# A change to a kernel

A Trainium2 kernel in raw Bass. Each change is traced through the code before it is run; then its result is given, and at the end why.

## The inputs

From the reference program:

~~~python
kernel_name = 'mk_decoder_preln_d1_seqx_r8_4970b2'
~~~

The reference program's inputs, by name, type and shape:

~~~text
x: float32 [4, 256, 256]
ctx_1024: float32 [4, 256, 128]
L0_attn_Wq: float32 [2048, 256]
L0_attn_Wk: float32 [512, 256]
L0_attn_Wv: float32 [512, 256]
L0_attn_Wo: float32 [256, 2048]
L0_xattn_in_proj_w: float32 [256, 128]
L0_xattn_conv_w: float32 [256, 4]
L0_xattn_conv_b: float32 [256]
L0_xattn_x_proj_w: float32 [40, 256]
L0_xattn_dt_proj_w: float32 [256, 8]
L0_xattn_dt_proj_b: float32 [256]
L0_xattn_A_log: float32 [256, 16]
L0_xattn_D: float32 [256]
L0_ffn_wq_gate: int32 [704, 256]
L0_ffn_s_gate: float32 [704]
L0_ffn_wq_up: int32 [704, 256]
L0_ffn_s_up: float32 [704]
L0_ffn_wq_down: int32 [256, 704]
L0_ffn_s_down: float32 [256]
~~~

## The kernel

This version passes the check below. Parts that the changes do not touch are left out, as marked.

~~~python
from contextlib import ExitStack
import numpy as np
import concourse.bass as bass
from concourse import mybir
F32 = mybir.dt.float32
BF16 = mybir.dt.bfloat16
I32 = mybir.dt.int32
ALU = mybir.AluOpType
ACT = mybir.ActivationFunctionType
AX = mybir.AxisListType
P = 128
B, S, HID = 4, 256, 256
H, KVH, HD = 32, 8, 64
GRP = H // KVH
TB = S // P
KT = HID // P
UNITS = B * KVH
ROT = (GRP + 1) * HD
QKC = ROT + HD
GC = (GRP + 2) * HD
NS = 16
DM = 128
DI = 256
EB = DI // P
DC = 4
DR = 8
XR = DR + 2 * NS
L = B * S
HF = 704
HT = -(-HF // P)
HP = [min(P, HF - P * i) for i in range(HT)]
EPS = 1e-5
ZERO_POINT = 128.0
MASKED = -3.0e38
LAG = 4
LAST_SCANS = [1, 2, 2, 2, 2, 2, 1, 0]
NPAR = DC + 3 + NS
def decoder_layer(nc, x, ctx_t, wqkv_t, wo_t, cos_t, sin_t, inproj_t, ssm_par, xproj_t, dtproj_t,
                  wgate_t, wup_t, wdown_t, s_gate, s_up, s_down, bc_scratch, out):
    ctx = ExitStack()
    with ctx:
        def sb(name, shape, dt=F32):
            return ctx.enter_context(nc.sbuf_tensor(name, shape, dt))
        def sem(name):
            return ctx.enter_context(nc.semaphore(name))
        wqkv = sb("wqkv", [P, KT, KVH, GC])
        wo = sb("wo", [P, H // 2, HID])
        wgu_i = sb("wgu_i", [P, 2, KT, HF], I32)
        wgu = wgu_i[:].bitcast(F32)
        wdn_i = sb("wdn_i", [P, HT, HID], I32)
        wdn = wdn_i[:].bitcast(F32)
        sgu = sb("sgu", [P, 2, HT])
        sdn = sb("sdn", [P, HID])
        cos_s = sb("cos_s", [P, TB, ROT])
        sin_s = sb("sin_s", [P, TB, ROT])
# ... lines 56 to 100 left out
        xdbl = attn_t[:].rearrange("p a s -> p (a s)")[0:XR, 3 * L:4 * L]
        flat_n = qkn[:].rearrange("p r t n -> p (r t n)")
        flat_t = qkt[:].rearrange("p r k s -> p (r k s)")
        sz = flat_n[:, 0:TB * HID].rearrange("p (t n) -> p t n", t=TB)
        gz = flat_n[:, TB * HID:2 * TB * HID].rearrange("p (t n) -> p t n", t=TB)
        xh2 = flat_t[:, 0:TB * HID].rearrange("p (t n) -> p t n", t=TB)
        xh2_t = flat_t[:, TB * HID:2 * TB * HID].rearrange("p (k n) -> p k n", k=KT)
        gate = ropec[:].rearrange("p t n -> p (t n)")[:, 0:2 * S].rearrange("p (r s) -> p r s", r=2)
        hid_t = prob1[:].rearrange("p a b s -> p (a b s)")[:, 0:HT * S].rearrange(
            "p (h s) -> p h s", h=HT)
        ps_s = ctx.enter_context(nc.psum_tensor("ps_s", [P, 3, 512], F32))
        ps_r = ctx.enter_context(nc.psum_tensor("ps_r", [P, 2, 512], F32))
        ps_p = ctx.enter_context(nc.psum_tensor("ps_p", [P, 2, 512], F32))
        ps_o = ctx.enter_context(nc.psum_tensor("ps_o", [P, 512], F32))
        x_in, ssm_in, wqkv_in, tab_in, wo_in, ffn_in = (
            sem(n) for n in ("x_in", "ssm_in", "wqkv_in", "tab_in", "wo_in", "ffn_in"))
        wqkv_in2, ctx_in, par_in = sem("wqkv_in2"), sem("ctx_in"), sem("par_in")
        bc_out, bc_in0, bc_in1, out_done = (sem(n) for n in ("bc_out", "bc_in0", "bc_in1", "out_done"))
        bc_in = [bc_in0, bc_in1]
        consts = sem("consts")
        ln_stat, ln_rstd, ln_x = sem("ln_stat"), sem("ln_rstd"), sem("ln_x")
        xt_ps, xt_sb, xt_ready = sem("xt_ps"), sem("xt_sb"), sem("xt_ready")
        v_chain, p_chain = sem("v_chain"), sem("p_chain")
# ... lines 124 to 135 left out
        wo_done = sem("wo_done")
# ... lines 137 to 156 left out
        gt_ps, x2_done, st2_done, r2_done = sem("gt_ps"), sem("x2_done"), sem("st2_done"), sem("r2_done")
        xh2_done, x2t_ps, x2t_sb = sem("xh2_done"), sem("x2t_ps"), sem("x2t_sb")
        bn2_done = sem("bn2_done")
        gu_ps, gate_done, hid_done = sem("gu_ps"), sem("gate_done"), sem("hid_done")
        dn_ps, res_done = sem("dn_ps"), sem("res_done")
        wq_done = sem("wq_done")
        LAST = B - 1
        def scans(b, g):
            if g < 0:
                return [(b, g - LAG)]
            if isinstance(b, int) and b == LAST:
                at = sum(LAST_SCANS[:g]) - LAG
                return [(b, at + i) for i in range(LAST_SCANS[g])]
            return [(b, g - LAG)] if not isinstance(b, int) or b * KVH + g >= LAG else []
# ... lines 171 to 173 left out
        def _(sp):
            sp.dma_start(xs[:], x.rearrange("(t p) n -> p t n", p=P)).then_inc(x_in, 16)
            sp.dma_start(xproj[:], xproj_t.rearrange("(e p) n -> p e n", p=P)).then_inc(ssm_in, 16)
            sp.dma_start(dtproj[:], dtproj_t).then_inc(ssm_in, 16)
            w = wqkv_t.rearrange("(k p) g n -> p k g n", p=P)
            sp.dma_start(wqkv[:, :, 0:2, :], w[:, :, 0:2, :]).then_inc(wqkv_in, 16)
            sp.dma_start(cos_s[:], cos_t.rearrange("(t p) n -> p t n", p=P)).then_inc(tab_in, 16)
            sp.dma_start(sin_s[:], sin_t.rearrange("(t p) n -> p t n", p=P)).then_inc(tab_in, 16)
            sp.dma_start(wqkv[:, :, 2:KVH, :], w[:, :, 2:KVH, :]).then_inc(wqkv_in2, 16)
            sp.wait_ge(xdbl_sb, 2)
            sp.dma_start(bc_scratch, xdbl[DR:XR, :]).then_inc(bc_out, 16)
            sp.wait_ge(bc_out, 16)
            def load_bc(n):
                for c in range(2):
                    sp.dma_start(bc[:, n, c, :], bc_scratch[c * NS + n:c * NS + n + 1, :].to_broadcast([P, L])
                                 ).then_inc(bc_in[n], 16)
            load_bc(0)
            sp.dma_start(wo[:], wo_t.rearrange("(k p) n -> p k n", p=P)).then_inc(wo_in, 16)
            for i, w in enumerate((wgate_t, wup_t)):
                sp.dma_start(wgu_i[:, i, :, :], w.rearrange("(k p) n -> p k n", p=P)).then_inc(ffn_in, 16)
            full = P * (HT - 1)
            sp.dma_start(wdn_i[:, 0:HT - 1, :], wdown_t[0:full, :].rearrange("(k p) n -> p k n", p=P)
                         ).then_inc(ffn_in, 16)
            sp.dma_start(wdn_i[0:HP[-1], HT - 1, :], wdown_t[full:HF, :]).then_inc(ffn_in, 16)
            for i, s in enumerate((s_gate, s_up)):
                with nc.allow_non_contiguous_dma(reason="704 scales, once"):
                    sp.dma_start(sgu[:, i, 0:HT - 1], s[0:full].rearrange("(k p) -> p k", p=P)
                                 ).then_inc(ffn_in, 16)
                    sp.dma_start(sgu[0:HP[-1], i, HT - 1:HT], s[full:HF].rearrange("(p k) -> p k", k=1)
                                 ).then_inc(ffn_in, 16)
            sp.dma_start(sdn[:], s_down.rearrange("(a n) -> a n", a=1).to_broadcast([P, HID])
                         ).then_inc(ffn_in, 16)
            sp.wait_ge(ssm_ready, 5)
            load_bc(1)
            with sp.Fori(0, NS // 2 - 1) as j:
                for k in range(2):
                    sp.wait_ge(hc_done, j * 4 + 2 * k + 2)
                    for c in range(2):
                        sp.dma_start(bc[:, k, c, :],
                                     bc_scratch[bass.ds(j * 2 + (c * NS + k + 2), 1), :].to_broadcast([P, L])
                                     ).then_inc(bc_in[k], 16)
            with sp.Fori(0, B) as b:
                sp.wait_ge(res_done, b + 1)
                sp.dma_start(out[bass.ds(b, 1), :, :].rearrange("b (t p) n -> p (b t) n", p=P),
                             x1[:, bass.ds(b * TB, TB), :]).then_inc(out_done, 16)
            sp.wait_ge(out_done, 16 * B)
        @block.gpsimd
        def _(pool):
# ... lines 222 to 227 left out
            nc.gpsimd.memset(conv_in[:, :, :, 0:DC - 1], 0.0).then_inc(consts, 1)
            pool.wait_ge(consts, 6)
            for m in (ident, ident_b):
                nc.gpsimd.affine_select(out=m[:], in_=m[:], compare_op=ALU.not_equal, fill=1.0, base=0,
                                        pattern=[[-1, P]], channel_multiplier=1).then_inc(consts, 1)
            m0 = mask_diag[:].rearrange("p (h k) -> p h k", h=GRP)
            nc.gpsimd.affine_select(out=m0, in_=m0, compare_op=ALU.is_ge, fill=MASKED, base=0,
                                    pattern=[[0, GRP], [-1, P]], channel_multiplier=1).then_inc(consts, 1)
            pool.wait_ge(ln_stat, B * TB)
            nc.gpsimd.tensor_scalar(rstd[:], mv[:, :, 1], EPS, 1.0, ALU.add, ALU.mult).then_inc(p_chain, 1)
            pool.wait_ge(p_chain, 1)
            nc.gpsimd.tensor_tensor(rstd[:], rstd[:], half[:], ALU.pow).then_inc(ln_rstd, 1)
            by_batch = lambda v: v.rearrange("p (b s) -> p b s", b=B)
            acc, tap = by_batch(du[:, 1, :]), by_batch(y[:, 1, :])
            pool.wait_ge(par_in, 16)
            pool.wait_ge(inp_sb, 2 * EB)
            nc.gpsimd.tensor_scalar(acc, conv_in[:, 1, :, 0:S], par[:, 1, 0:1], par[:, 1, DC:DC + 1],
                                    ALU.mult, ALU.add).then_inc(conv_done1, 1)
            for j in range(1, DC):
                if j > 1:
                    pool.wait_ge(conv_done1, 2 * j - 1)
                nc.gpsimd.tensor_scalar(tap, conv_in[:, 1, :, j:j + S], par[:, 1, j:j + 1], 1.0,
                                        ALU.mult, ALU.mult).then_inc(conv_done1, 1)
                pool.wait_ge(conv_done1, 2 * j)
                nc.gpsimd.tensor_tensor(acc, acc, tap, ALU.add).then_inc(conv_done1, 1)
            nc.gpsimd.memset(rsum[:], 0.0).then_inc(state_free, 1)
            nc.gpsimd.memset(rinv[:], 0.0).then_inc(state_free, 1)
            def add_rope(b, g):
                u = mulof(b, KVH) + g
                for t in range(TB):
                    pool.wait_ge(rope_mul, u * 4 + 2 * (t + 1))
                    if t == 0 and not (isinstance(b, int) and 8 * b + g < 2):
                        pool.wait_ge(qkt_done, u * 2 - 2)
                    o = qkn[:, g % 2, t, :]
                    nc.gpsimd.tensor_tensor(o[:, 0:ROT], ropec[:, t, :], ropes[:, t, :], ALU.add
                                            ).then_inc(rope_add, 1)
                    nc.gpsimd.tensor_tensor(o[:, ROT:QKC], ropec[:, t, ROT - HD:], ropes[:, t, ROT - HD:],
                                            ALU.add).then_inc(rope_add, 1)
            def normalise(b, g):
                u = mulof(b, KVH) + g
                pool.wait_ge(consts, 9)
                pool.wait_ge(rinv_done, u + 1)
                for h in range(GRP):
                    nc.gpsimd.tensor_scalar(prob0[:, g % 2, h, :], prob0[:, g % 2, h, :],
                                            rinv[:, g % 2, h:h + 1], 1.0, ALU.mult, ALU.mult
                                            ).then_inc(norm_done, 1)
                for h in range(GRP):
                    nc.gpsimd.tensor_scalar(prob1[:, g % 2, h, :], prob1[:, g % 2, h, :],
                                            rinv[:, g % 2, GRP + h:GRP + h + 1], 1.0, ALU.mult, ALU.mult
                                            ).then_inc(norm_done, 1)
            def add_y(b, g):
                u = mulof(b, KVH) + g
                pool.wait_ge(hc_done, u + 1)
                pool.wait_ge(state_free, u + 1)
                nc.gpsimd.tensor_tensor(y[:, g % 2, :], y[:, g % 2, :], state[:, g % 2, :], ALU.add
                                        ).then_inc(state_free, 1)
            add_rope(0, 0)
            add_rope(0, 1)
            normalise(0, 0)
            def x1_rstd(lo, hi, step):
                r = rstd1[:, lo * TB:hi * TB]
                pool.wait_ge(st1_done, hi * TB)
                nc.gpsimd.tensor_scalar(r, mv1[:, lo * TB:hi * TB, 1], EPS, 1.0, ALU.add, ALU.mult
                                        ).then_inc(p_chain, 1)
                pool.wait_ge(p_chain, step)
                nc.gpsimd.tensor_tensor(r, r, half[:, lo * TB:hi * TB], ALU.pow).then_inc(r1_done, 1)
            def batch(b, first, last):
                for g in range(KVH):
                    if not (last and g + 2 >= KVH):
                        add_rope(b, g + 2)
                    if not (first and g == 0):
                        for v in scans(b, g - 1):
                            add_y(*v)
                    if not (last and g + 1 >= KVH):
                        normalise(b, g + 1)
                    if last and g == 2:
                        x1_rstd(0, LAST, 2)
            batch(0, True, False)
            with pool.Fori(1, LAST) as b:
                batch(b, False, False)
            batch(LAST, False, True)
            def ffn_rstd(b):
                pool.wait_ge(st2_done, mulof(b, TB) + TB)
                nc.gpsimd.tensor_tensor(rstd2[:], mv2[:, :, 1], eps[:], ALU.add).then_inc(p_chain, 1)
                pool.wait_ge(p_chain, b + (4 if not isinstance(b, int) else 3))
                nc.gpsimd.tensor_tensor(rstd2[:], rstd2[:], half[:, 0:TB], ALU.pow).then_inc(r2_done, 1)
            ffn_rstd(0)
            x1_rstd(LAST, B, 4)
            with pool.Fori(1, B) as b:
                ffn_rstd(b)
        @block.scalar
        def _(act):
            def copy_qkt(b, g):
                u = mulof(b, KVH) + g
                slot = g - 2
                for t in range(TB):
                    act.wait_ge(qkt_done, u * 2 + t + 1)
                    bank = (5 * slot + 3 + t) % 2
                    nc.scalar.activation(qkt[:, g % 2, :, t * P:(t + 1) * P],
                                         ps_r[:, bank, 0:3 * P].rearrange("p (k s) -> p k s", k=3), ACT.Copy
                                         ).then_inc(qkt_copied, 1)
            def exps(b, g, part):
                u = mulof(b, KVH) + g
                act.wait_ge(nmax_done, u * 3 + 3 - part)
                r = g % 2
                for k in range(GRP if part == 0 else 2):
# ... lines 334 to 340 left out
            def copy_pt(b, g, fill):
                u = mulof(b, KVH) + g
                act.wait_ge(pt_done, u * 3 + fill + 1)
                nc.scalar.activation(pt[:, fill, :], ps_r[:, (5 * g + fill) % 2, :], ACT.Copy
                                     ).then_inc(pt_act, 1)
            def copy_attn(b, g):
                u = mulof(b, KVH) + g
                act.wait_ge(pv_done, u + 1)
                if g == 0 and not (isinstance(b, int) and b == 0):
                    act.wait_ge(wo_done, b + 1)
                nc.scalar.activation(attn_t[:, 2 * g:2 * g + 2, :],
                                     ps_o[:].rearrange("p (k s) -> p k s", k=2), ACT.Copy
                                     ).then_inc(attn_copied, 1)
            def decays(b, g):
                u = mulof(b, KVH) + g
                n = b * (KVH // 2) + g // 2
                act.wait_ge(decay_free, u + 1)
                nc.scalar.activation(
                    decay[:, g % 2, :].rearrange("p (b s) -> p b s", b=B)[:, :, 1:],
                    delta[:, g % 2, :].rearrange("p (b s) -> p b s", b=B)[:, :, 1:],
                    ACT.Exp, scale=a_neg[:, g % 2, bass.ds(n, 1)]).then_inc(decay_done, 1)
# ... lines 362 to 365 left out
            act.sem_inc(attn_copied, 1)
            act.wait_ge(consts, 6)
            for i in range(2 * EB):
                e, h = divmod(i, 2)
# ... lines 370 to 390 left out
            def prepare_scan(g):
                for e in range(EB):
                    if g == 0:
                        act.wait_ge(dt_v, 2 * (e + 1))
                        nc.scalar.activation(decay[:, e, :], delta[:, e, :], ACT.Abs).then_inc(sp_e, 1)
                        act.wait_ge(sp_e, 2 * e + 1)
                        nc.scalar.activation(decay[:, e, :], decay[:, e, :], ACT.Exp, scale=-1.0
                                             ).then_inc(sp_e, 1)
                    elif g == 1:
                        act.wait_ge(sp_w, e + 1)
                        nc.scalar.activation(y[:, e, :], state[:, e, :], ACT.Ln).then_inc(sp_l, 1)
                if g == LAG - 1:
                    act.wait_ge(ssm_ready, 5)
            act.wait_ge(bc_out, 16)
            def batch(b, first, last):
                for g in range(KVH):
                    copy_pt(b, g, 0)
                    nxt = not (last and g + 1 >= KVH)
                    if nxt:
                        exps(b, g + 1, 2)
                    copy_pt(b, g, 2)
                    if nxt:
                        exps(b, g + 1, 1)
                        exps(b, g + 1, 0)
                    if not (last and g + 2 >= KVH):
                        copy_qkt(b, g + 2)
                    copy_attn(b, g)
                    if first and g < LAG:
                        prepare_scan(g)
                    if last:
                        for v in scans(b, g + 1) if g + 1 < KVH else []:
                            decays(*v)
                        if g == KVH - 2:
                            act.wait_ge(r1_done, 2)
                            silu_z(0)
                    elif not first or g + 1 >= LAG:
                        decays(b, g + 1 - LAG)
            def silu_z(b):
                if not (isinstance(b, int) and b == 0):
                    act.wait_ge(gz_done, b)
                for t in range(TB):
                    nc.scalar.activation(sz[:, t, :], x1[:, bass.ds(b * TB + t, 1), :], ACT.Silu,
                                         bias=nmr1[:, bass.ds(b * TB + t, 1)],
                                         scale=rstd1[:, bass.ds(b * TB + t, 1)]).then_inc(sz_done, 1)
            def copy_x2t(b):
                act.wait_ge(x2t_ps, b + 1)
                nc.scalar.activation(xh2_t, ps_r[:, 1, :].rearrange("p (k s) -> p k s", k=KT),
                                     ACT.Copy).then_inc(x2t_sb, 1)
            def gates(b):
                for i in range(HT):
                    act.wait_ge(gu_ps, b * HT + i + 1)
                    if not (isinstance(b, int) and b == 0 and i < 2):
                        act.wait_ge(hid_done, b * HT + i - 1)
                    m = HP[i]
                    nc.scalar.activation(gate[0:m, i % 2, :], ps_s[0:m, i % 3, 0:S], ACT.Silu,
                                         scale=sgu[0:m, 0, i:i + 1]).then_inc(gate_done, 1)
            def ffn(b, last):
                if not last:
                    silu_z(b + 1)
                gates(b)
                if not last:
                    copy_x2t(b + 1)
            batch(0, True, False)
            with act.Fori(1, LAST) as b:
                batch(b, False, False)
            batch(LAST, False, True)
            copy_x2t(0)
            act.wait_ge(ffn_in, 16 * 9)
            ffn(0, False)
            act.wait_ge(r1_done, 4)
            with act.Fori(1, LAST) as b:
                ffn(b, False)
            ffn(LAST, True)
        @block.vector
        def _(dve):
            chain = [0]
            def then(ins):
                chain[0] += 1
                ins.then_inc(v_chain, 1)
                dve.wait_ge(v_chain, chain[0])
# ... lines 471 to 481 left out
            for i in range(B * TB):
                nc.vector.tensor_scalar(x1[:, i, :], xs[:, i, :], mv[:, i, 0:1], rstd[:, i:i + 1],
                                        ALU.subtract, ALU.mult).then_inc(ln_x, 1)
            dve.wait_ge(xt_sb, 1)
            nc.vector.tensor_copy(xt[:], xt_all[:, :, 0:S]).then_inc(xt_ready, 1)
            def rope(b, g):
                u = mulof(b, KVH) + g
                for t in range(TB):
# ... lines 490 to 492 left out
                    q = ps_p[:, t, 0:ROT]
                    nc.vector.tensor_tensor(ropec[:, t, :], q, cos_s[:, t, :], ALU.mult).then_inc(rope_mul, 1)
                    swapped = q.rearrange("p (h two d) -> p h two d", two=2, d=HD // 2)[:, :, ::-1, :]
                    nc.vector.tensor_tensor(
                        ropes[:, t, :].rearrange("p (h two d) -> p h two d", two=2, d=HD // 2), swapped,
                        sin_s[:, t, :].rearrange("p (h two d) -> p h two d", two=2, d=HD // 2),
                        ALU.mult).then_inc(rope_mul, 1)
                    nc.vector.tensor_copy(vv[:, g % 4, t, :], ps_p[:, t, ROT:GC]).then_inc(v_copied, 1)
            def negmax(b, g):
                u = mulof(b, KVH) + g
                for part in (2, 1, 0):
                    dve.wait_ge(score_done, u * 3 + 3 - part)
                    k, c = (GRP, 0) if part == 0 else (2, GRP + 2 * (part - 1))
                    nc.vector.tensor_reduce(nmax[:, g % 2, c:c + k],
                                            ps_s[:, part, :].rearrange("p (k s) -> p k s", k=k),
                                            AX.X, ALU.max, negate=True).then_inc(nmax_done, 1)
            def reciprocals(b, g):
                u = mulof(b, KVH) + g
                dve.wait_ge(exp_done, u * 8 + 8)
                if not (isinstance(b, int) and 8 * b + g < 2):
                    dve.wait_ge(norm_done, u * 8 - 7)
                nc.vector.reciprocal(rinv[:, g % 2, :], rsum[:, g % 2, :]).then_inc(rinv_done, 1)
# ... lines 515 to 533 left out
            def prepare_scan(g):
                if g == 1:
# ... lines 536 to 541 left out
                    for e in range(EB):
                        dve.wait_ge(sp_w, e + 1)
                        nc.vector.scalar_tensor_tensor(decay[:, e, :], state[:, e, :], 1.0, decay[:, e, :],
                                                       ALU.subtract, ALU.subtract).then_inc(sp_c, 1)
                if g >= 2:
                    e = g - 2
# ... lines 548 to 559 left out
            def drive(b, g):
                u = mulof(b, KVH) + g
                n = b * (KVH // 2) + g // 2
                r = (g // 2) % 2
                dve.wait_ge(bc_in[r], (b * 2 + g // 4 + 1) * 32)
                dve.wait_ge(state_free, u + 1)
                nc.vector.tensor_tensor(state[:, g % 2, :], du[:, g % 2, :], bc[:, r, 0, :], ALU.mult
                                        ).then_inc(drive_done, 1)
            def scan(b, g):
                u = mulof(b, KVH) + g
                dve.wait_ge(drive_done, u + 1)
                dve.wait_ge(decay_done, u + 1)
                nc.vector.tensor_tensor_scan(state[:, g % 2, :], decay[:, g % 2, :], state[:, g % 2, :], 0.0,
                                             ALU.mult, ALU.add).then_inc(decay_free, 1)
            def times_c(b, g):
                u = mulof(b, KVH) + g
                dve.wait_ge(decay_free, u + 3)
                nc.vector.tensor_tensor(state[:, g % 2, :], state[:, g % 2, :],
                                        bc[:, (g // 2) % 2, 1, :], ALU.mult).then_inc(hc_done, 1)
            def copy_pt(b, g):
                u = mulof(b, KVH) + g
                dve.wait_ge(pt_done, u * 3 + 2)
                nc.vector.tensor_copy(pt[:, 1, :], ps_r[:, (5 * g + 1) % 2, :]).then_inc(pt_dve, 1)
            def next_x(b):
                dve.wait_ge(proj_done, b * 16 + 16)
                nc.vector.tensor_copy(xt[:], xt_all[:, :, bass.ds((b + 1) * S, S)]).then_inc(xt_ready, 1)
            def add_attention(b):
                dve.wait_ge(wo_done, b + 2)
                nc.vector.tensor_tensor(x1[:, bass.ds(b * TB, TB), :],
                                        ps_o[:].rearrange("p (t n) -> p t n", t=TB),
                                        xs[:, bass.ds(b * TB, TB), :], ALU.add).then_inc(x1_done, 1)
            def dequantise():
                dve.wait_ge(ffn_in, 16 * 9)
                nc.vector.tensor_scalar(wgu, wgu_i[:], ZERO_POINT, None, ALU.subtract).then_inc(wq_done, 1)
                for i in range(HT):
                    m = HP[i]
                    nc.vector.scalar_tensor_tensor(wdn[0:m, i, :], wdn_i[0:m, i, :], ZERO_POINT,
                                                   sdn[0:m, :], ALU.subtract, ALU.mult).then_inc(wq_done, 1)
            def x1_stats(lo, hi):
                dve.wait_ge(x1_done, 1 + hi)
                for i in range(lo * TB, hi * TB):
                    nc.vector.bn_stats(stats[:, i, :], x1[:, i, :]).then_inc(v_chain, 1)
                chain[0] += (hi - lo) * TB
                dve.wait_ge(v_chain, chain[0])
                for i in range(lo * TB, hi * TB):
                    nc.vector.bn_aggr(mv1[:, i, :], stats[:, i, :]).then_inc(st1_done, 1)
            def x1_nmr(lo, hi, step):
                dve.wait_ge(r1_done, step)
                nc.vector.scalar_tensor_tensor(nmr1[:, lo * TB:hi * TB], mv1[:, lo * TB:hi * TB, 0], -1.0,
                                               rstd1[:, lo * TB:hi * TB], ALU.mult, ALU.mult
                                               ).then_inc(r1_done, 1)
            def batch(b, first, last):
                for g in range(KVH):
                    if not (last and g + 2 >= KVH):
                        rope(b, g + 2)
                    if not (last and g + 1 >= KVH):
                        negmax(b, g + 1)
                    if g == 0 and not first:
                        add_attention(b - 1)
                    copy_pt(b, g)
                    units = scans(b, g)
                    if units:
                        drive(*units[0])
                        scan(*units[0])
                    if not (last and g + 1 >= KVH):
                        reciprocals(b, g + 1)
                    if units:
                        times_c(*units[0])
                    for v in units[1:]:
                        drive(*v)
                        scan(*v)
                        times_c(*v)
                    if first and g < LAG:
                        prepare_scan(g)
                    if g == 4 and not last:
                        next_x(b)
                    if last and g == 1:
                        x1_stats(0, LAST)
                    if last and g == 3:
                        x1_nmr(0, LAST, 1)
                    if last and g == KVH - 2:
                        dequantise()
            dve.wait_ge(xt_sb, B)
            batch(0, True, False)
            with dve.Fori(1, LAST) as b:
                batch(b, False, False)
            batch(LAST, False, True)
            dve.wait_ge(state_free, UNITS + 2)
            def gate_z(b):
                dve.wait_ge(sz_done, b * TB + TB)
                if not (isinstance(b, int) and b == 0):
                    dve.wait_ge(gt_ps, b)
                nc.vector.tensor_tensor(gz, y[:, :, bass.ds(b * S, S)], sz, ALU.mult).then_inc(gz_done, 1)
            def norm_x2(b):
                dve.wait_ge(gt_ps, b + 1)
                nc.vector.tensor_tensor(xs[:, bass.ds(b * TB, TB), :],
                                        ps_r[:, 0, :].rearrange("p (t n) -> p t n", t=TB),
                                        x1[:, bass.ds(b * TB, TB), :], ALU.add).then_inc(x2_done, 1)
                dve.wait_ge(x1_done, 2)
                dve.wait_ge(x2_done, b + 1)
                for t in range(TB):
                    nc.vector.bn_stats(stats[:, t, :], xs[:, bass.ds(b * TB + t, 1), :].rearrange(
                        "p a n -> p (a n)")).then_inc(bn2_done, 1)
                dve.wait_ge(x1_done, 2)
                dve.wait_ge(bn2_done, b * TB + TB)
                for t in range(TB):
                    nc.vector.bn_aggr(mv2[:, t, :], stats[:, t, :]).then_inc(st2_done, 1)
                dve.wait_ge(r2_done, b + 1)
                dve.wait_ge(st2_done, b * TB + TB)
                for t in range(TB):
                    nc.vector.tensor_scalar(xh2[:, t, :], xs[:, bass.ds(b * TB + t, 1), :], mv2[:, t, 0:1],
                                            rstd2[:, t:t + 1], ALU.subtract, ALU.mult).then_inc(xh2_done, 1)
            def hidden(b):
                for i in range(HT):
                    m = HP[i]
                    dve.wait_ge(gate_done, b * HT + i + 1)
                    if i == 0 and not (isinstance(b, int) and b == 0):
                        dve.wait_ge(dn_ps, b * TB)
                    nc.vector.scalar_tensor_tensor(hid_t[0:m, i, :], ps_s[0:m, i % 3, S:2 * S],
                                                   sgu[0:m, 1, i:i + 1], gate[0:m, i % 2, :],
                                                   ALU.mult, ALU.mult).then_inc(hid_done, 1)
            def result(b):
                dve.wait_ge(dn_ps, b * TB + TB)
                nc.vector.tensor_tensor(x1[:, bass.ds(b * TB, TB), :], ps_p[:, :, 0:HID],
                                        xs[:, bass.ds(b * TB, TB), :], ALU.add).then_inc(res_done, 1)
            def ffn(b, last):
                if not last:
                    gate_z(b + 1)
                hidden(b)
                if not last:
                    norm_x2(b + 1)
                result(b)
            gate_z(0)
            norm_x2(0)
            add_attention(LAST)
            x1_stats(LAST, B)
            x1_nmr(LAST, B, 3)
            ffn(0, False)
            with dve.Fori(1, LAST) as b:
                ffn(b, False)
            ffn(LAST, True)
        @block.tensor
        def _(pe):
            pe.sem_inc(wo_done, 1)
# ... lines 704 to 721 left out
            def project(b, g):
                u = mulof(b, KVH) + g
                gg = g % KVH
                if gg == 0:
                    pe.wait_ge(xt_ready, b + 1 + g // KVH)
                for t in range(TB):
                    if not (isinstance(b, int) and 8 * b + g < 1):
                        pe.wait_ge(rope_mul, u * 4 - 2 * (TB - 1 - t))
                        pe.wait_ge(v_copied, u * 2 - (TB - 1 - t))
                    for k in range(KT):
                        last = nc.tensor.matmul(ps_p[:, t, 0:GC], xt[:, k, t * P:(t + 1) * P],
                                                wqkv[:, k, gg, :], start=(k == 0), stop=(k == KT - 1))
                    last.then_inc(proj_done, 1)
            def transpose_qk(b, g):
                u = mulof(b, KVH) + g
                slot = g - 2
                for t in range(TB):
                    pe.wait_ge(rope_add, u * 4 + 2 * (t + 1))
                    bank = (5 * slot + 3 + t) % 2
                    if t == 0:
                        if isinstance(b, int) and b == 0 and g == 0:
                            pe.wait_ge(xt_sb, B)
                        else:
                            pe.wait_ge(qkt_copied, u * 2)
                        if slot >= 0:
                            pe.wait_ge(pt_dve, u)
                    elif slot >= 0:
                        pe.wait_ge(pt_act, u * 2 - 1)
                    for k in range(3):
                        last = nc.tensor.transpose(ps_r[:, bank, k * P:(k + 1) * P],
                                                   qkn[:, g % 2, t, k * P:(k + 1) * P], ident[:])
                    last.then_inc(qkt_done, 1)
# ... lines 754 to 758 left out
                def dot(bank, col, h, t, keys, start=False):
                    lo = (h % 2) * HD
                    return nc.tensor.matmul(ps_s[:, bank, col:col + keys],
                                            qkt[lo:lo + HD, r, h // 2, t * P:(t + 1) * P],
                                            qkt[lo:lo + HD, r, 2, 0:keys], start=start, stop=False)
                def mask(bank):
                    if bank == 0:
                        o, m = ps_s[:, 0, :], mask_diag[:]
                    else:
                        o = ps_s[:, bank, :].rearrange("p (h t k) -> p h t k", h=2, t=TB)[:, :, 1, :]
                        m = mask_diag[:, 0:2 * P].rearrange("p (h k) -> p h k", h=2)
                    nc.tensor.matmul(o, ident_b[:], m, start=False, stop=True).then_inc(score_done, 1)
# ... lines 771 to 809 left out
            def values(b, g):
                u = mulof(b, KVH) + g
                if not (isinstance(b, int) and 8 * b + g < 1):
                    pe.wait_ge(attn_copied, u + 1)
                    if g == 0:
                        pe.wait_ge(x1_done, b + 1)
                pe.wait_ge(v_copied, u * 2 + 2)
                pe.wait_ge(pt_act, u * 2 + 3)
                pe.wait_ge(pt_dve, u + 2)
                for pair in range(GRP // 2):
                    for part in range(2):
                        for odd in range(2):
                            o = ps_o[odd * HD:(odd + 1) * HD, :]
                            if part == 0:
                                last = nc.tensor.matmul(o[:, pair * S:(pair + 1) * S], vv[:, g % 4, 0, :],
                                                        pt[:, pair, odd * S:(odd + 1) * S], start=True, stop=False)
                            else:
                                h = 2 * pair + odd
                                last = nc.tensor.matmul(o[:, pair * S + P:(pair + 1) * S], vv[:, g % 4, 1, :],
                                                        pt[:, 2, h * P:(h + 1) * P], start=False, stop=True)
                last.then_inc(pv_done, 1)
            def out_project(b):
                pe.wait_ge(wo_in, 16)
                pe.wait_ge(attn_copied, b * 8 + 9)
                for t in range(TB):
                    for k in range(H // 2):
                        last = nc.tensor.matmul(ps_o[:, t * HID:(t + 1) * HID], attn_t[:, k, t * P:(t + 1) * P],
                                                wo[:, k, :], start=(k == 0), stop=(k == H // 2 - 1))
                last.then_inc(wo_done, 1)
            pe.wait_ge(wqkv_in, 16)
            project(0, 0)
            project(0, 1)
            transpose_qk(0, 0)
            transpose_qk(0, 1)
            pe.wait_ge(ssm_in, 32)
# ... lines 845 to 864 left out
            def batch(b, first, last):
                for g in range(KVH):
                    if not (last and g + 1 >= KVH):
                        scores(b, g + 1)
                    if g == 0 and not first:
                        out_project(b - 1)
                    transpose_p(b, g, not (last and g + 1 >= KVH))
                    if not (last and g + 3 >= KVH):
                        project(b, g + 3)
                    if not (last and g + 2 >= KVH):
                        transpose_qk(b, g + 2)
                    values(b, g)
                if last:
                    transpose_gz(0)
                    out_project(b)
            def transpose_gz(b):
                pe.wait_ge(gz_done, b + 1)
                if isinstance(b, int) and b == 0:
                    pe.wait_ge(pt_dve, 1 + UNITS)
                    pe.wait_ge(pt_act, 1 + 2 * UNITS)
                else:
                    pe.wait_ge(x2_done, b)
                for lt in range(TB):
                    for et in range(EB):
                        last = nc.tensor.transpose(ps_r[:, 0, lt * HID + et * P:lt * HID + (et + 1) * P],
                                                   gz[:, et, lt * P:(lt + 1) * P], ident[:])
                last.then_inc(gt_ps, 1)
            def transpose_x2(b):
                pe.wait_ge(xh2_done, b * TB + TB)
                if not (isinstance(b, int) and b == 0):
                    pe.wait_ge(x2t_sb, b)
                for k in range(KT):
                    for t in range(TB):
                        last = nc.tensor.transpose(ps_r[:, 1, k * S + t * P:k * S + (t + 1) * P],
                                                   xh2[:, t, k * P:(k + 1) * P], ident[:])
                last.then_inc(x2t_ps, 1)
            def gate_up(b):
                pe.wait_ge(x2t_sb, b + 1)
                for i in range(HT):
                    m = HP[i]
                    if not (isinstance(b, int) and b == 0 and i < 3):
                        pe.wait_ge(hid_done, b * HT + i - 2)
                    for w in range(2):
                        for k in range(KT):
                            last = nc.tensor.matmul(ps_s[0:m, i % 3, w * S:(w + 1) * S],
                                                    wgu[:, w, k, i * P:i * P + m], xh2_t[:, k, :],
                                                    start=(k == 0), stop=(k == KT - 1))
                    last.then_inc(gu_ps, 1)
            def down(b):
                pe.wait_ge(hid_done, b * HT + HT)
                if not (isinstance(b, int) and b == 0):
                    pe.wait_ge(res_done, b)
                for t in range(TB):
                    for i in range(HT):
                        m = HP[i]
                        last = nc.tensor.matmul(ps_p[:, t, 0:HID], hid_t[0:m, i, t * P:(t + 1) * P],
                                                wdn[0:m, i, :], start=(i == 0), stop=(i == HT - 1))
                    last.then_inc(dn_ps, 1)
            def ffn(b, last):
                if not last:
                    transpose_gz(b + 1)
                gate_up(b)
                down(b)
                if not last:
                    transpose_x2(b + 1)
            batch(0, True, False)
            with pe.Fori(1, LAST) as b:
                batch(b, False, False)
            batch(LAST, False, True)
            pe.wait_ge(wq_done, 1 + HT)
            transpose_x2(0)
            ffn(0, False)
            with pe.Fori(1, LAST) as b:
                ffn(b, False)
            ffn(LAST, True)
def kernel(x, ctx_1024, L0_attn_Wq, L0_attn_Wk, L0_attn_Wv, L0_attn_Wo, L0_xattn_in_proj_w, L0_xattn_conv_w,
# ... lines 941 to 949 left out
    cos_t = (np.tile(cos, (1, 2 * (GRP + 1))) * scale).astype(np.float32)
    sin_t = (np.tile(np.concatenate([-sin, sin], 1), (1, GRP + 1)) * scale).astype(np.float32)
# ... lines 952 to 974 left out
    args = [nc.dram_tensor(k, v.shape, mybir.dt.from_np(v.dtype), kind="ExternalInput").ap()
            for k, v in arrays.items()]
    bc_scratch = nc.dram_tensor("bc_scratch", (2 * NS, L), F32, kind="Internal").ap()
    out = nc.dram_tensor("out", (B, S, HID), F32, kind="ExternalOutput").ap()
# ... lines 979 to 982 left out
~~~

## The check

Each version is built for the chip and then run in the instruction-level simulator with its race detector on. The run must end, and the outputs must be finite and agree with the reference within bounds. A version can fail by a data race, a semaphore race, a deadlock, NaN or inf, wrong values, a read of memory that it has not written, or a refusal by the build. The simulator fills memory that was never written with NaN and refuses most reads of bytes that still belong to an earlier tile.

## Change 1, to the kernel above

~~~diff
--- before.py
+++ after.py
@@ -4,6 +4,7 @@
 from concourse import mybir
 F32 = mybir.dt.float32
 BF16 = mybir.dt.bfloat16
+F16 = mybir.dt.float16
 I32 = mybir.dt.int32
 ALU = mybir.AluOpType
 ACT = mybir.ActivationFunctionType
@@ -33,7 +34,7 @@
 ZERO_POINT = 128.0
 MASKED = -3.0e38
 LAG = 4
-LAST_SCANS = [1, 2, 2, 2, 2, 2, 1, 0]
+LAST_SCANS = [1, 1, 1, 2, 1, 2, 2, 2]
 NPAR = DC + 3 + NS
 def decoder_layer(nc, x, ctx_t, wqkv_t, wo_t, cos_t, sin_t, inproj_t, ssm_par, xproj_t, dtproj_t,
                   wgate_t, wup_t, wdown_t, s_gate, s_up, s_down, bc_scratch, out):
@@ -45,8 +46,8 @@
             return ctx.enter_context(nc.semaphore(name))
         wqkv = sb("wqkv", [P, KT, KVH, GC])
         wo = sb("wo", [P, H // 2, HID])
-        wgu_i = sb("wgu_i", [P, 2, KT, HF], I32)
-        wgu = wgu_i[:].bitcast(F32)
+        wgu_i = sb("wgu_i", [P, KT, HF], I32)
+        wgu = sb("wgu", [P, 2, KT, HF], F16)
         wdn_i = sb("wdn_i", [P, HT, HID], I32)
         wdn = wdn_i[:].bitcast(F32)
         sgu = sb("sgu", [P, 2, HT])
@@ -104,7 +105,7 @@
         sz = flat_n[:, 0:TB * HID].rearrange("p (t n) -> p t n", t=TB)
         gz = flat_n[:, TB * HID:2 * TB * HID].rearrange("p (t n) -> p t n", t=TB)
         xh2 = flat_t[:, 0:TB * HID].rearrange("p (t n) -> p t n", t=TB)
-        xh2_t = flat_t[:, TB * HID:2 * TB * HID].rearrange("p (k n) -> p k n", k=KT)
+        xh2_t = flat_t[:, TB * HID:2 * TB * HID].bitcast(F16).rearrange("p (c k n) -> p c k n", c=2, k=KT)
         gate = ropec[:].rearrange("p t n -> p (t n)")[:, 0:2 * S].rearrange("p (r s) -> p r s", r=2)
         hid_t = prob1[:].rearrange("p a b s -> p (a b s)")[:, 0:HT * S].rearrange(
             "p (h s) -> p h s", h=HT)
@@ -114,6 +115,7 @@
         ps_o = ctx.enter_context(nc.psum_tensor("ps_o", [P, 512], F32))
         x_in, ssm_in, wqkv_in, tab_in, wo_in, ffn_in = (
             sem(n) for n in ("x_in", "ssm_in", "wqkv_in", "tab_in", "wo_in", "ffn_in"))
+        up_in = sem("up_in")
         wqkv_in2, ctx_in, par_in = sem("wqkv_in2"), sem("ctx_in"), sem("par_in")
         bc_out, bc_in0, bc_in1, out_done = (sem(n) for n in ("bc_out", "bc_in0", "bc_in1", "out_done"))
         bc_in = [bc_in0, bc_in1]
@@ -160,6 +162,7 @@
         gu_ps, gate_done, hid_done = sem("gu_ps"), sem("gate_done"), sem("hid_done")
         dn_ps, res_done = sem("dn_ps"), sem("res_done")
         wq_done = sem("wq_done")
+        x2lo_done = sem("x2lo_done")
         LAST = B - 1
         def scans(b, g):
             if g < 0:
@@ -189,8 +192,7 @@
                                  ).then_inc(bc_in[n], 16)
             load_bc(0)
             sp.dma_start(wo[:], wo_t.rearrange("(k p) n -> p k n", p=P)).then_inc(wo_in, 16)
-            for i, w in enumerate((wgate_t, wup_t)):
-                sp.dma_start(wgu_i[:, i, :, :], w.rearrange("(k p) n -> p k n", p=P)).then_inc(ffn_in, 16)
+            sp.dma_start(wgu_i[:], wgate_t.rearrange("(k p) n -> p k n", p=P)).then_inc(ffn_in, 16)
             full = P * (HT - 1)
             sp.dma_start(wdn_i[:, 0:HT - 1, :], wdown_t[0:full, :].rearrange("(k p) n -> p k n", p=P)
                          ).then_inc(ffn_in, 16)
@@ -205,6 +207,8 @@
                          ).then_inc(ffn_in, 16)
             sp.wait_ge(ssm_ready, 5)
             load_bc(1)
+            sp.wait_ge(wq_done, 1)
+            sp.dma_start(wgu_i[:], wup_t.rearrange("(k p) n -> p k n", p=P)).then_inc(up_in, 16)
             with sp.Fori(0, NS // 2 - 1) as j:
                 for k in range(2):
                     sp.wait_ge(hc_done, j * 4 + 2 * k + 2)
@@ -312,8 +316,9 @@
                 pool.wait_ge(p_chain, b + (4 if not isinstance(b, int) else 3))
                 nc.gpsimd.tensor_tensor(rstd2[:], rstd2[:], half[:, 0:TB], ALU.pow).then_inc(r2_done, 1)
             ffn_rstd(0)
-            x1_rstd(LAST, B, 4)
-            with pool.Fori(1, B) as b:
+            ffn_rstd(1)
+            x1_rstd(LAST, B, 5)
+            with pool.Fori(2, B) as b:
                 ffn_rstd(b)
         @block.scalar
         def _(act):
@@ -434,7 +439,7 @@
                                          scale=rstd1[:, bass.ds(b * TB + t, 1)]).then_inc(sz_done, 1)
             def copy_x2t(b):
                 act.wait_ge(x2t_ps, b + 1)
-                nc.scalar.activation(xh2_t, ps_r[:, 1, :].rearrange("p (k s) -> p k s", k=KT),
+                nc.scalar.activation(xh2_t[:, 0, :, :], ps_r[:, 1, :].rearrange("p (k s) -> p k s", k=KT),
                                      ACT.Copy).then_inc(x2t_sb, 1)
             def gates(b):
                 for i in range(HT):
@@ -455,7 +460,7 @@
                 batch(b, False, False)
             batch(LAST, False, True)
             copy_x2t(0)
-            act.wait_ge(ffn_in, 16 * 9)
+            act.wait_ge(ffn_in, 16 * 8)
             ffn(0, False)
             act.wait_ge(r1_done, 4)
             with act.Fori(1, LAST) as b:
@@ -588,9 +593,14 @@
                 nc.vector.tensor_tensor(x1[:, bass.ds(b * TB, TB), :],
                                         ps_o[:].rearrange("p (t n) -> p t n", t=TB),
                                         xs[:, bass.ds(b * TB, TB), :], ALU.add).then_inc(x1_done, 1)
-            def dequantise():
-                dve.wait_ge(ffn_in, 16 * 9)
-                nc.vector.tensor_scalar(wgu, wgu_i[:], ZERO_POINT, None, ALU.subtract).then_inc(wq_done, 1)
+            def dequantise_gate():
+                dve.wait_ge(ffn_in, 16 * 8)
+                nc.vector.tensor_scalar(wgu[:, 0, :, :], wgu_i[:], ZERO_POINT, None, ALU.subtract
+                                        ).then_inc(wq_done, 1)
+            def dequantise_up_down():
+                dve.wait_ge(up_in, 16)
+                nc.vector.tensor_scalar(wgu[:, 1, :, :], wgu_i[:], ZERO_POINT, None, ALU.subtract
+                                        ).then_inc(wq_done, 1)
                 for i in range(HT):
                     m = HP[i]
                     nc.vector.scalar_tensor_tensor(wdn[0:m, i, :], wdn_i[0:m, i, :], ZERO_POINT,
@@ -637,8 +647,10 @@
                         x1_stats(0, LAST)
                     if last and g == 3:
                         x1_nmr(0, LAST, 1)
-                    if last and g == KVH - 2:
-                        dequantise()
+                    if first and g == KVH - 3:
+                        dequantise_gate()
+                    if first and g == KVH - 1:
+                        dequantise_up_down()
             dve.wait_ge(xt_sb, B)
             batch(0, True, False)
             with dve.Fori(1, LAST) as b:
@@ -650,7 +662,7 @@
                 if not (isinstance(b, int) and b == 0):
                     dve.wait_ge(gt_ps, b)
                 nc.vector.tensor_tensor(gz, y[:, :, bass.ds(b * S, S)], sz, ALU.mult).then_inc(gz_done, 1)
-            def norm_x2(b):
+            def sum_x2(b):
                 dve.wait_ge(gt_ps, b + 1)
                 nc.vector.tensor_tensor(xs[:, bass.ds(b * TB, TB), :],
                                         ps_r[:, 0, :].rearrange("p (t n) -> p t n", t=TB),
@@ -664,20 +676,24 @@
                 dve.wait_ge(bn2_done, b * TB + TB)
                 for t in range(TB):
                     nc.vector.bn_aggr(mv2[:, t, :], stats[:, t, :]).then_inc(st2_done, 1)
+            def norm_x2(b):
                 dve.wait_ge(r2_done, b + 1)
                 dve.wait_ge(st2_done, b * TB + TB)
                 for t in range(TB):
                     nc.vector.tensor_scalar(xh2[:, t, :], xs[:, bass.ds(b * TB + t, 1), :], mv2[:, t, 0:1],
                                             rstd2[:, t:t + 1], ALU.subtract, ALU.mult).then_inc(xh2_done, 1)
-            def hidden(b):
-                for i in range(HT):
-                    m = HP[i]
-                    dve.wait_ge(gate_done, b * HT + i + 1)
-                    if i == 0 and not (isinstance(b, int) and b == 0):
-                        dve.wait_ge(dn_ps, b * TB)
-                    nc.vector.scalar_tensor_tensor(hid_t[0:m, i, :], ps_s[0:m, i % 3, S:2 * S],
-                                                   sgu[0:m, 1, i:i + 1], gate[0:m, i % 2, :],
-                                                   ALU.mult, ALU.mult).then_inc(hid_done, 1)
+            def split_x2(b):
+                dve.wait_ge(x2t_sb, b + 1)
+                nc.vector.tensor_tensor(xh2_t[:, 1, :, :], ps_r[:, 1, :].rearrange("p (k s) -> p k s", k=KT),
+                                        xh2_t[:, 0, :, :], ALU.subtract).then_inc(x2lo_done, 1)
+            def hidden(b, i):
+                m = HP[i]
+                dve.wait_ge(gate_done, b * HT + i + 1)
+                if i == 0 and not (isinstance(b, int) and b == 0):
+                    dve.wait_ge(dn_ps, b * TB)
+                nc.vector.scalar_tensor_tensor(hid_t[0:m, i, :], ps_s[0:m, i % 3, S:2 * S],
+                                               sgu[0:m, 1, i:i + 1], gate[0:m, i % 2, :],
+                                               ALU.mult, ALU.mult).then_inc(hid_done, 1)
             def result(b):
                 dve.wait_ge(dn_ps, b * TB + TB)
                 nc.vector.tensor_tensor(x1[:, bass.ds(b * TB, TB), :], ps_p[:, :, 0:HID],
@@ -685,16 +701,23 @@
             def ffn(b, last):
                 if not last:
                     gate_z(b + 1)
-                hidden(b)
+                for i in range(HT):
+                    hidden(b, i)
+                    if i == 2 and not last:
+                        sum_x2(b + 1)
+                    if i == 4 and not last:
+                        norm_x2(b + 1)
                 if not last:
-                    norm_x2(b + 1)
+                    split_x2(b + 1)
                 result(b)
             gate_z(0)
+            sum_x2(0)
             norm_x2(0)
+            split_x2(0)
+            ffn(0, False)
             add_attention(LAST)
             x1_stats(LAST, B)
             x1_nmr(LAST, B, 3)
-            ffn(0, False)
             with dve.Fori(1, LAST) as b:
                 ffn(b, False)
             ffn(LAST, True)
@@ -828,14 +851,15 @@
                                 last = nc.tensor.matmul(o[:, pair * S + P:(pair + 1) * S], vv[:, g % 4, 1, :],
                                                         pt[:, 2, h * P:(h + 1) * P], start=False, stop=True)
                 last.then_inc(pv_done, 1)
-            def out_project(b):
+            def out_project(b, blocks=range(TB)):
                 pe.wait_ge(wo_in, 16)
                 pe.wait_ge(attn_copied, b * 8 + 9)
-                for t in range(TB):
+                for t in blocks:
                     for k in range(H // 2):
                         last = nc.tensor.matmul(ps_o[:, t * HID:(t + 1) * HID], attn_t[:, k, t * P:(t + 1) * P],
                                                 wo[:, k, :], start=(k == 0), stop=(k == H // 2 - 1))
-                last.then_inc(wo_done, 1)
+                if t == TB - 1:
+                    last.then_inc(wo_done, 1)
             pe.wait_ge(wqkv_in, 16)
             project(0, 0)
             project(0, 1)
@@ -875,8 +899,9 @@
                         transpose_qk(b, g + 2)
                     values(b, g)
                 if last:
+                    out_project(b, [0])
                     transpose_gz(0)
-                    out_project(b)
+                    out_project(b, [1])
             def transpose_gz(b):
                 pe.wait_ge(gz_done, b + 1)
                 if isinstance(b, int) and b == 0:
@@ -892,23 +917,25 @@
             def transpose_x2(b):
                 pe.wait_ge(xh2_done, b * TB + TB)
                 if not (isinstance(b, int) and b == 0):
-                    pe.wait_ge(x2t_sb, b)
+                    pe.wait_ge(x2lo_done, b)
                 for k in range(KT):
                     for t in range(TB):
                         last = nc.tensor.transpose(ps_r[:, 1, k * S + t * P:k * S + (t + 1) * P],
                                                    xh2[:, t, k * P:(k + 1) * P], ident[:])
                 last.then_inc(x2t_ps, 1)
-            def gate_up(b):
-                pe.wait_ge(x2t_sb, b + 1)
-                for i in range(HT):
+            def gate_up(b, tiles):
+                pe.wait_ge(x2lo_done, b + 1)
+                for i in tiles:
                     m = HP[i]
                     if not (isinstance(b, int) and b == 0 and i < 3):
                         pe.wait_ge(hid_done, b * HT + i - 2)
                     for w in range(2):
                         for k in range(KT):
-                            last = nc.tensor.matmul(ps_s[0:m, i % 3, w * S:(w + 1) * S],
-                                                    wgu[:, w, k, i * P:i * P + m], xh2_t[:, k, :],
-                                                    start=(k == 0), stop=(k == KT - 1))
+                            for c in range(2):
+                                last = nc.tensor.matmul(ps_s[0:m, i % 3, w * S:(w + 1) * S],
+                                                        wgu[:, w, k, i * P:i * P + m], xh2_t[:, c, k, :],
+                                                        start=(k == 0 and c == 0),
+                                                        stop=(k == KT - 1 and c == 1))
                     last.then_inc(gu_ps, 1)
             def down(b):
                 pe.wait_ge(hid_done, b * HT + HT)
@@ -921,17 +948,18 @@
                                                 wdn[0:m, i, :], start=(i == 0), stop=(i == HT - 1))
                     last.then_inc(dn_ps, 1)
             def ffn(b, last):
+                gate_up(b, range(0, 3))
                 if not last:
                     transpose_gz(b + 1)
-                gate_up(b)
-                down(b)
+                gate_up(b, range(3, HT))
                 if not last:
                     transpose_x2(b + 1)
+                down(b)
             batch(0, True, False)
             with pe.Fori(1, LAST) as b:
                 batch(b, False, False)
             batch(LAST, False, True)
-            pe.wait_ge(wq_done, 1 + HT)
+            pe.wait_ge(wq_done, 2 + HT)
             transpose_x2(0)
             ffn(0, False)
             with pe.Fori(1, LAST) as b:
~~~

### Trace

1. The diff, in order.
- F16 alias added.
- `LAST_SCANS` becomes `[1, 1, 1, 2, 1, 2, 2, 2]`.
- `wgu_i` shrinks to one int32 matrix; `wgu` becomes its own fp16 tensor.
- `xh2_t` becomes an fp16 view with a hi/lo axis c.
- Semaphores `up_in` and `x2lo_done` are added.
- SP: the gate weights load under `ffn_in`; the up weights load later into `wgu_i` under `up_in`, after `wq_done` 1.
- Pool: `ffn_rstd(1)` is peeled, the step becomes 5, the loop starts at 2.
- ACT: `copy_x2t` writes the c=0 half; the `ffn_in` wait is 16*8.
- DVE: dequantise splits in two and moves into batch 0; `norm_x2` splits into `sum_x2` and `norm_x2`; `split_x2` is new; `hidden` is per tile; `ffn(0)` precedes `add_attention(LAST)`.
- PE: `out_project` by block, `gate_up` in two ranges with two c passes, `transpose_x2` before `down`, `wq_done` wait 2 + HT.

2. Space and shapes. Old `wgu_i` took 2*2*704*4 = 11264 bytes per partition. New: 2*704*4 + 2*2*704*2 = 5632 + 5632 = 11264. No growth. `xh2_t`: 512 fp32 words become 1024 fp16 elements = 2*2*256. Shapes fit.

3. Weight loading. `ffn_in` increments: gate 1, `wdn_i` 2, scales 4, `sdn` 1, so 8*16, which matches `ffn_in, 16 * 8` on both ACT and DVE. Could the up load overwrite gate weights still being read? `sp.wait_ge(wq_done, 1)` follows the increment on the gate `tensor_scalar`, so the read has completed. Could SP and DVE block each other? DVE reaches `dequantise_gate()` at batch 0, g=5, after units 0 and 1 were driven at g=4 and g=5. These need `bc_in[0]` at 32, given by `load_bc(0)`. Unit 2 at g=6 needs `bc_in[1]` at 32, from `load_bc(1)`, issued before the new wait. At g=7 DVE waits `up_in` 16, which SP issues after `wq_done` 1. No cycle. `wq_done` totals 1 + 1 + HT, equal to PE's 2 + HT.

4. fp16 operands. `wgu` receives int32 minus 128 from VectorE in SBUF. Small integers are exact in fp16. Both matmul operands are fp16. `split_x2` has one PSUM input, `ps_r` bank 1, and one SBUF input, which the Trainium skill's PSUM page permits (at most one tensor input from PSUM). It waits `x2t_sb`, so the hi half is written and ACT has left the bank. PE's next write to that bank waits `x2lo_done`. Accumulation starts only at k=0, c=0 per group. Closed.

5. FFN order. Trip b=0: PE does tiles 0-2, `transpose_gz(1)`, tiles 3-5, `transpose_x2(1)`, `down(0)`. DVE does `gate_z(1)`, hidden 0-2, `sum_x2(1)`, hidden 3-4, `norm_x2(1)`, hidden 5, `split_x2(1)`, `result(0)`. ACT does `silu_z(1)`, gates 0-5, `copy_x2t(1)`. `split_x2(1)` needs `x2t_sb` 2, which needs gates 0-5 (hidden 0-3 free them) and `x2t_ps` 2. No cycle. The copy overwrites `xh2_t` only after `x2t_ps`, incremented behind all gate_up matmuls on PE; the skill's TensorE page says matmuls complete in program order. The middle trip (b=1) has the same shape; the last trip skips the look-ahead.

6. Pool chain. `p_chain`: LN gives 1, the first `x1_rstd` 2, `ffn_rstd(0)` 3, `ffn_rstd(1)` waits 1+3 = 4, `x1_rstd(LAST, B, 5)` 5, loop b=2 waits 2+4 = 6. Consistent. `r1_done` runs 1, 2, 3, 4 as before, with ACT waiting 4 only after `ffn(0)`. Block-split `out_project` increments `wo_done` only when t = 1. Closed.

7. The scan schedule. Sum of the new list: 1+1+1+2+1+2+2+2 = 12, the same as the old. Which units does each slot give for the last batch? Slot 0: -4; 1: -3; 2: -2; 3: -1, 0; 4: 1; 5: 2, 3; 6: 4, 5; 7: 6, 7. The old list gave slot 7 nothing, as its first seven entries already summed to 12.

8. Do the consumers visit slot 7? DVE loops g = 0..7 over `scans(b, g)`, so units 6 and 7 are driven, scanned and multiplied at g=7. ACT at g uses `scans(b, g + 1) if g + 1 < KVH`, so at g=6 it emits decays for slot 7. Slot 0's decay came from batch LAST-1 at g=7, `decays(b, 4)`. Both are served.

9. Does Pool visit slot 7? Its loop is `for g in range(KVH)` with `for v in scans(b, g - 1): add_y(*v)`. In the last batch, g=0 gives slot -1, that is (LAST, -5); g=7 gives slot 6, that is units 4 and 5. Slot 7 would need g=8, and range(KVH) stops at 7. After `batch(LAST, False, True)` come `ffn_rstd(0)` and others; no `add_y` is printed there. So units 6 and 7 of batch 3 (u = 30, 31) never get their `add_y`.

10. Count of `state_free`. Two memsets give 2; each `add_y` gives 1. UNITS = 4*8 = 32; 30 are performed, giving 32. DVE after the last batch executes `dve.wait_ge(state_free, UNITS + 2)` = 34. Does another line increment it? The printed add_y count in the old version, 32 + 2 = 34, exactly meets the wait, so the left-out lines supply none needed. The semaphore remains at 32.

11. Is the stop reached, or does something block earlier? At slot 7, `drive` for u=31 needs `state_free` 32: met by 2 + 30. For u=30 it needs 31: met. At slot 6, unit 5 needs unit 3's `add_y`, Pool g=6, which follows normalise(6), fed by DVE's reciprocals at g=5. No earlier cycle. DVE then stands at 34 for ever; `gate_z(0)` never runs, so `gz_done` remains 0, PE stands in `transpose_gz(0)`, Pool in `ffn_rstd(0)` on `st2_done`, ACT in `copy_x2t(0)`, SP on `res_done`.

12. Left-out parts (scores, transpose_p, parts of prepare_scan and rope) are untouched and do not bear on this count.

13. Weighing. The fp16 split, the weight reload and the reordered FFN all close on printed waits. The missing slot-7 `add_y` is certain on every schedule: 32 against 34. The forecast is a hang at `dve.wait_ge(state_free, UNITS + 2)`.

Verdict before the run: it deadlocks (chance of passing: 3 in 100).

### Result

The version deadlocked.

~~~text
DeadlockException: Deadlock detected!
simulate(): machine quiescent with 12 timeline(s) still parked — deadlock:
  The program has branches, so an instruction said to be still to come may never run.
  Core 0: DVE is stuck at I-2801 (EventSemaphore, just before kernel.py:664): state_free (Sem160) is 32 and must be >= 34. Everything found on this core that adds to it has run; PL I-776 (TensorTensor, kernel.py:286) is the last in program order.
  Core 0: PE is stuck at I-4801 (EventSemaphore, just before kernel.py:914): gz_done (Sem165) is 0 and must be >= 1. DVE I-2802 (TensorTensor, kernel.py:664) would add 1, but comes 1 instruction after I-2801, where DVE is stuck; 2 more instructions would add to it.
  Core 0: ACT is stuck at I-1610 (Activation, kernel.py:442): x2t_ps (Sem171) is 0 and must be >= 1. PE I-4829 (Matmult, kernel.py:923) would add 1, but comes 26 instruc
~~~

## Trying a fix

Steps 9 and 10 found this fault. DVE's `state_free` 32, wanted 34, is two memsets plus 30 `add_y`; slot 7's pair is missing. PE's `gz_done` and ACT's `x2t_ps`, both 0, follow from it, and the message is cut there. Pool must visit slot 7 after its last batch loop.

~~~diff
--- before.py
+++ after.py
@@ -307,4 +307,7 @@
                     if last and g == 2:
                         x1_rstd(0, LAST, 2)
+                if last:
+                    for v in scans(b, KVH - 1):
+                        add_y(*v)
             batch(0, True, False)
             with pool.Fori(1, LAST) as b:
~~~

The two added calls cover u = 30 and 31 and bring `state_free` to 34. Their waits, `hc_done` 31 and 32 and `state_free` 31 and 32, are met by DVE's slot 7 and by the additions before them, so no cycle arises. They come before `ffn_rstd(0)` and leave `p_chain` alone. The risk is the reordered FFN and the fp16 split, which have not run yet; their printed counts and buffer reuses close. Chance of passing: 88 in 100.

The patched version passed the check.

The run confirms that two additions after Pool's last loop let the program end with agreeing outputs; it was not run on a chip. This cures the fault: it supplies the missing sums in `y` as well as the count, adds no wait beyond those inside `add_y`, and gives up no part of the change. The drain could equally stand after `batch(LAST, False, True)`, ahead of `ffn_rstd(0)`. The fp16 and FFN hunks passed only together, so none is proven alone.

## Why change 1 failed

The deciding rule comes from the code: a counted wait needs as many increments as it names, and an engine that runs one slot behind needs a turn after its loop when the last slot holds work. Before the change, the final 0 in `LAST_SCANS` kept slot 7 empty, so Pool's loop needed no such turn. A chip would be harmed too (not run): the Trainium skill's page on debugging hangs names unsatisfiable semaphore waits as a cause of hangs.

The trace in hindsight. The forecast before the first run was right. Step 9 decided it by running Pool's lagged loop to its last trip, and step 10 turned that into a count. Step 5 names b=1 alone as the middle trip, but with `LAST` = 3 the loop `Fori(1, LAST)` runs b=1 and b=2, both of the same shape. Step 10 inferred from the old count that left-out lines add nothing that the wait could use; the message bears it out. Step 4 took the weights to be small integers, whose range is not printed. The patched version keeps the fp16 split, the weight reload and the reordered FFN and passes, which supports steps 3 to 6 for the simulator, though not for a chip. The places given in step 11 for Pool and SP do not appear in the printed part of the message.

To carry over. When a schedule table shifts work into its last slot, run each engine's loop over that table to its end: a consumer that lags by one slot needs a drain after the loop, and its total must be checked against the final counted wait.
